# A change to a kernel

A Trainium2 kernel in raw Bass for eight cores. Each change is traced through the code before it is run; then its result is given, and at the end why.

## The inputs

The reference program's inputs, by name, type and shape, before any split over the cores:

~~~text
x: float32 [128, 64, 512]
cond_2048: float32 [128, 512]
L0_cond_coupling: float32 [512, 512]
L0_cond_bias: float32 [512]
L1_cond_W_emb: float32 [512, 1024]
L1_cond_b_emb: float32 [1024]
L1_cond_g_norm: float32 [512]
L1_cond_W_qkv: float32 [512, 1536]
L1_cond_g_q: float32 [32]
L1_cond_g_k: float32 [32]
L1_cond_W_out: float32 [512, 512]
~~~

## The kernel

This version passes the check below. Parts that the changes do not touch are left out, as marked.

~~~python
from contextlib import ExitStack
import numpy as np
import concourse.bass as bass
from concourse import mybir
F32 = mybir.dt.float32
F32R = mybir.dt.float32r
F16 = mybir.dt.float16
I32 = mybir.dt.int32
ALU = mybir.AluOpType
ACT = mybir.ActivationFunctionType
AX = mybir.AxisListType
CORES = 8
P = 128
DT, EPSILON, ALPHA, BETA, CLAMP = 0.01, 0.08, 0.7, 0.8, 20.0
HEADS, EPS = 16, 1e-6
STAGES = 4
P_SHIFT = ALPHA / BETA
def rk4_weights():
    q1, q2, q3, q4, p, drive = np.eye(6)
    half = 0.5 * DT
# ... lines 21 to 26 left out
    base = [
        q1 + half * (drive - p),
        q1 + half * (drive - p2),
        q1 + DT * (drive - p3),
        (q2 + 2 * q3 + q4 - q1) / 3.0 + DT / 6.0 * (drive - p4),
    ]
    step = [half, half, DT, DT / 6.0]
    return step, base, p_next
def fhn_attention_program():
    B, T, N = 16, 64, 512
    C = N // P
    CB = C * B
    HALF = CB // 2
    D = N // HEADS
    HG = P // D
    G = HEADS // HG
    HP = HEADS // 2
    TT = P // B
    TILES = T // TT
# ... lines 46 to 52 left out
    STEP, BASE, PNEXT = rk4_weights()
    Q1, Q2, Q3, Q4, PP, DR = range(6)
    STEP_IN = [STEP[3], STEP[0], STEP[1], STEP[2]]
    GAIN = [[float(BASE[s][i] * STEP_IN[i] / STEP[s]) for i in range(4)] for s in range(4)]
    PGAIN = [float(BASE[s][PP] / STEP[s]) for s in range(4)]
    QTOP = [float(PNEXT[i] * STEP_IN[i]) for i in range(4)]
    PTOP = float(PNEXT[PP])
# ... lines 60 to 77 left out
    out = nc.dram_tensor("out", (B, T, N), F32, kind="ExternalOutput").ap()
    x1_scratch = nc.dram_tensor("x1_scratch", (B, T, N), F32, kind="Internal").ap()
    v_scratch = nc.dram_tensor("v_scratch", (B, 2, T, N), F32, kind="Internal").ap()
    with ExitStack() as ctx:
        def sb(name, shape, dt=F32):
            return ctx.enter_context(nc.sbuf_tensor(name, shape, dt))
        def sem(name):
# ... lines 85 to 92 stand in the diff
        ps_sumsq = psum[:, 4, 0:1]
        ps_qkv = [psum[:, 5 + n, :] for n in range(3)]
        ps_shift, ps_gain = (psum[:, 5 + n, 0:CB].rearrange("p (c b) -> p c b", b=B) for n in range(2))
        ps_O, ps_oT, ps_Y = [psum[:, 0, :], psum[:, 6, :]], psum[:, 1, :], psum[:, 7, :]
        ps_S = psum[:, 2:4, :].rearrange("p a n -> p (a n)")
        ps_PT = psum[:, 4:6, :].rearrange("p a n -> p (a n)")
        ident = sb("ident", [P, P])
        ident_16 = sb("ident_16", [P, P], F16)
        ones = sb("ones", [P, P])
        minus_half = sb("minus_half", [P, 1])
        coup_f32 = sb("coup_f32", [P, C, N])
        coup_hi = sb("coup_hi", [P, C, N], F16)
        coup_lo = sb("coup_lo", [P, C, N], F16)
# ... lines 106 to 122 left out
        scale = sb("scale", [P, 1])
        unscale = sb("unscale", [P, 1])
        q_scale = sb("q_scale", [P, STAGES])
        sq_scale = sb("sq_scale", [P, STAGES])
        q_limit = sb("q_limit", [P, 2])
        p_limit = sb("p_limit", [P, 2])
# ... lines 129 to 135 stand in the diff
        tanh_first = sb("tanh_first", [P, C, B], F16)
# ... lines 137 to 152 stand in the diff
        x1_tile = [sb(f"x1_tile{k}", [P, C, B, TT]) for k in range(2)]
        x1_sq = sb("x1_sq", [P, C, P])
        x1_sq_sum = sb("x1_sq_sum", [P, P])
        mean_sq = sb("mean_sq", [P, 1])
# ... lines 157 to 161 left out
        x1_row = sb("x1_row", [P, N])
# ... lines 163 to 195 left out
        ident_zero, ident_ready, ones_ready, half_ready, zeros_ready = (
            sem(n) for n in ("ident_zero", "ident_ready", "ones_ready", "half_ready", "zeros_ready"))
        max_ready1, maxT_ready, row_max_ready, max_spread, scale_step, scale_ready, scalars_ready = (
            sem(n) for n in ("max_ready1", "maxT_ready", "row_max_ready", "max_spread", "scale_step", "scale_ready",
                             "scalars_ready"))
        coup_hi_ready, coup_lo_ready, bias_ready = sem("coup_hi_ready"), sem("coup_lo_ready"), sem("bias_ready")
        emb_done, emb_step, emb_ready = sem("emb_done"), sem("emb_step"), sem("emb_ready")
        wqkv_hi_ready, wqkv_lo_ready = sem("wqkv_hi_ready"), sem("wqkv_lo_ready")
        wout_hi_ready, wout_lo_ready = sem("wout_hi_ready"), sem("wout_lo_ready")
# ... lines 205 to 219 stand in the diff
        x1_turned, x1_row_ready, qkv_done, shift_rows_ready = (
            sem(n) for n in ("x1_turned", "x1_row_ready", "qkv_done", "shift_rows_ready"))
        qk_scaled, v_scaled, qk_row_ready, v_row_ready = (
            sem(n) for n in ("qk_scaled", "v_scaled", "qk_row_ready", "v_row_ready"))
        x1_stored, v_stored = sem("x1_stored"), sem("v_stored")
        qk_sq_ready, qk_sum_ready, head_eps_ready, head_rms_ready, qk_normed = (
            sem(n) for n in ("qk_sq_ready", "qk_sum_ready", "head_eps_ready", "head_rms_ready", "qk_normed"))
        qk_turned, QT_ready, KT_ready = sem("qk_turned"), sem("QT_ready"), sem("KT_ready")
        v_loaded, x1_loaded, y_stored = (
            [sem(f"{n}{k}") for k in range(2)] for n in ("v_loaded", "x1_loaded", "y_stored"))
        KT_diag_act, KT_diag_dve, S_ready, max_ready, shifted_ready, probs_ready = (
            sem(n) for n in ("KT_diag_act", "KT_diag_dve", "S_ready", "max_ready", "shifted_ready", "probs_ready"))
        sum_ready, rcp_ready, PT_ready, PT_copied, O_ready, o_ready, oT_ready = (
            sem(n) for n in ("sum_ready", "rcp_ready", "PT_ready", "PT_copied", "O_ready", "o_ready", "oT_ready"))
        oT_hi_ready, oT_lo_ready, Y_ready, Y_copied, resid_ready, y_ready = (
            sem(n) for n in ("oT_hi_ready", "oT_lo_ready", "Y_ready", "Y_copied", "resid_ready", "y_ready"))
        def x_wait(eng, t):
            eng.wait_ge(x_in[t * XCH // T], 16)
        def tanh_of(n):
            return tanh_f32[n % 2] if n % STAGES else tanh_step[n // STAGES % 2]
        def stage_in(n):
            return q_first if n == 0 else stage_out[(n - 1) % STAGES]
        LAST = TILES - 1
        def halves_before(d):
            return sum(PRODUCT_HALVES[slot % 4] for slot in range(d))
        def at(slot):
            return [(tile, slot - SLOTS * (tile + 1)) for tile in range(LAST) if 0 <= slot - SLOTS * (tile + 1) < LASTS]
        def x1_flat(tile):
            return x1_tile[tile % 2][:, :, :, :].rearrange("p c b t -> p c (b t)")
        def by_step(a):
            return a.rearrange("p (b t) -> p b t", t=TT)
        def to_steps(a):
            return a.unsqueeze(2).to_broadcast([P, B, TT])
        def one_in_two(a, e):
# ... lines 254 to 268 stand in the diff
        PART_PIECES = C * N // PIECE
        WQKV_AT, WOUT_AT = 5, 66
        GAINS_AT, DIAG_ZERO_AT = [54, 55], [169, 173]
        WQKV_LO_AT = [7 + k for k in range(len(QKV_PIECES))]
# ... lines 273 to 328 left out
        def _(pe):
            def background(slot):
                if EMB_AT <= slot < EMB_AT + 2 * C * C // EMB_PER_SLOT:
                    if slot == EMB_AT:
                        pe.wait_ge(wemb_in, 16)
                    for j in range(EMB_PER_SLOT):
                        chunk, k = divmod((slot - EMB_AT) * EMB_PER_SLOT + j, C)
                        to = (ps_shift, ps_gain)[chunk // C][:, chunk % C, :]
                        chunk = (chunk + C) % (2 * C)
                        mm = pe.matmul(to, wemb_f32[:, k, chunk * P:(chunk + 1) * P], cond_sb[:, k, :],
                                       start=(k == 0), stop=(k == C - 1))
                        if k == C - 1:
                            mm.then_inc(emb_done, 1)
                for tile, i in [(-1, slot - SHIFT_AT + QKV_AT)] + at(slot):
                    if tile >= 0 and i in SUMSQ_AT:
                        sum_squares(tile, [c for c in range(C) if SUMSQ_AT[c] == i])
                    if tile >= 0 and i == TURN_AT:
# ... lines 346 to 352 stand in the diff
                if tile:
                    pe.wait_ge(x1_row_ready, 2 * tile)
                for c in chunks:
                    pe.wait_ge(x1_sq_ready, C * tile + c + 1)
                    mm = pe.matmul(ps_sumsq, x1_sq[:, c, :], ones[:, 0:1], start=(c == 0), stop=(c == C - 1))
                    if c == C - 1:
                        mm.then_inc(sumsq_ready, 1)
            def turn(tile):
                pe.wait_ge(mean_ready, tile + 1)
                for c in range(C):
                    mm = pe.transpose(ps_tile[:, c * P:(c + 1) * P], x1_flat(tile)[:, c, :], ident[:, :])
                    if c == C - 1:
                        mm.then_inc(x1_turned, 1)
            def turn_qk(tile, part, groups, bank):
                for g in groups:
                    if g == 0:
# ... lines 369 to 376 stand in the diff
            def project(run, lo, hi):
                tile = run - 1
                for j in range(lo // 2, (hi + 1) // 2):
                    part, r = divmod(j, PRODUCTS)
                    n0, n1 = (max(lo, 2 * j) - 2 * j) * N // 2, (min(hi, 2 * j + 2) - 2 * j) * N // 2
                    x_hi, x_lo = xg_hi[run % 2], xg_lo[run % 2]
                    a, w = ((x_hi, wqkv_hi), (x_hi, wqkv_lo), (x_lo, wqkv_hi))[r // C]
                    c = r % C
                    first = part == (1 if tile == LAST else 0)
                    if first and r < C:
                        pe.wait_ge(xg_hi_ready, C * run + c + 1)
                    if first and r >= 2 * C:
                        pe.wait_ge(xg_lo_ready, C * run + c + 1)
                    if r == 0:
                        if run == 0:
                            pe.wait_ge((emb_ready, emb_step, emb_step)[part], 1)
                            pe.wait_ge(wqkv_hi_ready, PART_PIECES * (part + 1))
                        elif run == 1:
# ... lines 395 to 400 stand in the diff
                        pe.wait_ge(wqkv_lo_ready, PART_PIECES * (part + 1))
                    mm = pe.matmul(ps_qkv[part][:, n0:n1], a[:, c, :], w[:, c, part * N + n0:part * N + n1],
                                   start=(r == 0), stop=(r == PRODUCTS - 1))
                    if r == PRODUCTS - 1 and n1 == N:
# ... lines 405 to 438 stand in the diff
            pe.wait_ge(row_max_ready, 1)
            pe.wait_ge(ones_ready, 1)
            pe.matmul(psum[:, 7, 0:1], ones[0:1, :], max_row[0:1, P:P + 1], start=True, stop=True).then_inc(max_spread, 1)
            for n in range(INST):
                couple(n)
                background(n)
            for slot in range(INST, INST + LASTS):
                background(slot)
            project(LAST + 1, 2 * PRODUCTS, 2 * (PRODUCTS + C))
            pe.wait_ge(x1_row_ready, 2 * LAST)
            pe.wait_ge(x1_sq_summed, 1)
            pe.matmul(ps_sumsq, x1_sq_sum[:, :], ones[:, 0:1], start=True, stop=True).then_inc(sumsq_ready, 1)
            project(LAST + 1, 2 * (PRODUCTS + C), 4 * PRODUCTS)
            project(LAST + 1, 0, 2 * PRODUCTS)
            turn(LAST)
            project(LAST + 1, 4 * PRODUCTS, 6 * PRODUCTS)
            turn_qk(LAST, 1, range(G), ps_qkv[1])
            turn_qk(LAST, 0, range(G // 2), ps_qkv[0])
            pe.wait_ge(KT_ready, 2 * TILES)
            turn_qk(LAST, 0, range(G // 2, G), ps_qkv[1])
            def scores(i):
                pe.wait_ge(QT_ready, 2 * TILES)
                pe.wait_ge(KT_diag_act, i + 1)
                pe.wait_ge(KT_diag_dve, i + 1)
                for g in range(G):
                    if i and g % (G // 2) == 0:
                        pe.wait_ge(shifted_ready, 2 * i - 1 + g // (G // 2))
                    for b in range(2):
                        mm = pe.matmul(ps_S[b * T:(b + 1) * T, g * HG * T:(g + 1) * HG * T],
# ... lines 468 to 471 left out
            def transpose_probs(i):
                pe.wait_ge(probs_ready, 2 * i + 2)
                for hp in range(HP):
                    mm = pe.transpose(ps_PT[:, hp * P:(hp + 1) * P],
                                      probs[:, 2 * hp:2 * hp + 2, :].rearrange("p h k -> p (h k)"), ident[:, :])
                mm.then_inc(PT_ready, 1)
            def attend(i):
# ... lines 479 to 482 left out
                for hp in range(HP):
                    for b in range(2):
                        mm = pe.matmul(ps_O[i % 2][b * T:(b + 1) * T, hp * 2 * D:(hp + 1) * 2 * D],
# ... lines 486 to 488 left out
            def transpose_o(i):
# ... lines 490 to 492 left out
                for c in range(C):
                    mm = pe.transpose(ps_oT[:, c * P:(c + 1) * P], o_row[:, c * P:(c + 1) * P], ident[:, :])
                mm.then_inc(oT_ready, 1)
            def project_out(i, groups):
                for j in groups:
# ... lines 498 to 504 left out
                    for c in range(C):
                        mm = pe.matmul(ps_Y, a[:, c, :], w[:, c, :], start=(j == 0 and c == 0), stop=(j == 2 and c == C - 1))
# ... lines 507 to 527 left out
        def _(act):
            to_q = [act.alloc_register(f"to_q{s}") for s in range(STAGES)]
            to_sq = [act.alloc_register(f"to_sq{s}") for s in range(STAGES)]
            def background(slot):
                if WQKV_AT <= slot < WQKV_AT + len(QKV_PIECES):
                    c, j = QKV_PIECES[slot - WQKV_AT]
                    cols = slice(j * PIECE, (j + 1) * PIECE)
# ... lines 535 to 537 left out
                if WOUT_AT <= slot < WOUT_AT + len(OUT_PIECES):
                    c, j = OUT_PIECES[slot - WOUT_AT]
                    cols = slice(j * PIECE, (j + 1) * PIECE)
# ... lines 541 to 546 left out
                if slot in SHIFT_COPY_AT:
                    j = SHIFT_COPY_AT.index(slot)
                    part, half = divmod(j, 2)
# ... lines 550 to 552 left out
                for tile, i in at(slot):
                    for c in (c for c in range(C) if SQ_AT[c] == i):
                        act.wait_ge(x1_ready, TT * (tile + 1))
                        if tile:
                            act.wait_ge(sumsq_ready, tile)
                        act.activation(x1_sq[:, c, :], x1_flat(tile)[:, c, :], ACT.Square).then_inc(x1_sq_ready, 1)
                    for c in (c for c in range(C) if HI_AT[c] == i):
                        split_xg(tile, c)
                    if i in ROW_AT:
                        copy_x1_row(tile, ROW_AT.index(i))
# ... lines 563 to 571 stand in the diff
                        act.wait_ge(rms_col_ready, tile + 1)
                        if tile:
                            act.wait_ge(qk_turned, 2 * tile)
                        act.activation(qk_row[:, j * PIECE:(j + 1) * PIECE], ps_qkv[part][:, half * PIECE:(half + 1) * PIECE],
                                       ACT.Copy, scale=rms_col[:, 0:1]).then_inc(qk_scaled, 1)
                    if i in V_COPY_AT:
                        e = V_COPY_AT.index(i)
# ... lines 579 to 590 left out
            def keep_qk(tile, part, bank, halves=range(2)):
                steps = slice(tile * TT, (tile + 1) * TT)
                act.wait_ge(qk_turned, 2 * tile + (part if tile < LAST else 1 - part) + 1)
                if tile == 0:
                    act.wait_ge(gqk_ready, 1)
                    act.wait_ge(wqkv_lo_ready, len(QKV_PIECES))
                for k in halves:
                    turned = bank[:, k * PIECE:(k + 1) * PIECE].rearrange("p (g b t) -> p g b t", g=G // 2, t=TT)
                    for g in range(G // 2):
                        if part == 0:
                            o = act.activation(QT_parts[k][:, g, :, steps], turned[:, g, :, :], ACT.Copy, scale=gqk_col[:, 0:1])
                        else:
                            o = act.activation(KT[:, k * G // 2 + g, :, steps], turned[:, g, :, :], ACT.Copy)
                    o.then_inc((QT_ready, KT_ready)[part], 1)
            def split_xg(tile, c):
                act.wait_ge(xg_ready, C * tile + c + 1)
                if tile:
                    act.wait_ge(qkv_done, 3 * tile)
                act.activation(xg_hi[(tile + 1) % 2][:, c, :], xg[:, c, :], ACT.Copy).then_inc(xg_hi_ready, 1)
            def copy_x1_row(tile, half):
                cols = slice(half * PIECE, (half + 1) * PIECE)
                act.wait_ge(x1_turned, tile + 1)
                if tile:
                    act.wait_ge(x1_stored, 16 * tile)
                act.activation(x1_row[:, cols], ps_tile[:, cols], ACT.Copy).then_inc(x1_row_ready, 1)
            def split_p(t):
# ... lines 617 to 628 stand in the diff
                    act.wait_ge(moved_ready, t - 1)
                for h in range(2):
                    half = slice(h * HALF, (h + 1) * HALF)
                    act.wait_ge(input_ready, 2 * n + h + 1)
                    act.activation(tanh_of(n)[:, half], stage_in(n)[:, half], ACT.Tanh, scale=to_q[s]).then_inc(tanh_f32_ready, 1)
            act.wait_ge(scale_ready, 1)
            for c in range(C):
                act.activation(coup_hi[:, c, :], coup_f32[:, c, :], ACT.Copy, scale=scale[:, 0:1]).then_inc(coup_hi_ready, 1)
            act.wait_ge(scalars_ready, 1)
            for n in range(INST):
                t, s = divmod(n, STAGES)
                if t == 0:
# ... lines 641 to 651 stand in the diff
                    act.wait_ge(zeros_ready, 3)
                    act.wait_ge(KT_ready, 2 * TILES)
                if i >= 2:
                    act.wait_ge(S_ready, 2 * i - 2)
                for h in range(HG // 2):
                    r = slice(h * D, (h + 1) * D)
                    o = act.activation(KT_diag[i % 2][r, :, :, h, :], KT[r, :, 2 * i:2 * i + 2, :], ACT.Copy)
# ... lines 659 to 714 left out
        def _(dve):
            stt = dve.scalar_tensor_tensor
            def mean_square(tile):
                dve.wait_ge(sumsq_ready, tile + 1)
                if tile:
                    dve.wait_ge(rms_col_ready, tile)
                dve.tensor_scalar(mean_sq[:, :], ps_sumsq, 1.0 / N, EPS, ALU.mult, ALU.add).then_inc(mean_ready, 1)
            def sum_heads(tile, j):
                heads = slice(j * HEADS // 2, (j + 1) * HEADS // 2)
                dve.wait_ge(qk_sq_ready, 4 * tile + j + 1)
                if tile:
                    dve.wait_ge(head_eps_ready, 4 * (tile - 1) + j + 1)
                dve.tensor_reduce(head_sum[:, heads], qk_sq[:, j % 2, :].rearrange("p (h d) -> p h d", d=D), AX.X, ALU.add).then_inc(qk_sum_ready, 1)
            def background(slot):
                if slot in GS_AT:
                    scale_and_shift(GS_AT.index(slot))
                if slot in GAINS_AT:
                    head_gains(GAINS_AT.index(slot))
                for tile, i in at(slot):
                    if i == MEAN_AT:
                        mean_square(tile)
                    for j in (j for j in range(4) if HEAD_SUM_AT[j] == i):
                        sum_heads(tile, j)
# ... lines 738 to 752 left out
            def last_tile():
# ... lines 754 to 768 left out
                for k, part in enumerate((1, 0)):
                    cols = slice(part * N, (part + 1) * N)
# ... lines 771 to 791 left out
            def scale_and_shift(step):
                cols = lambda a: a.unsqueeze(2).to_broadcast([P, C, B])
# ... lines 794 to 802 left out
            def head_gains(step):
                if step == 0:
                    dve.wait_ge(gcols_in, 16 * 2 * HG)
                    dve.tensor_tensor(gqk_col[:, :], gq_col[:, :], gk_col[:, :], ALU.mult).then_inc(gqk_step, 1)
                else:
                    dve.wait_ge(gqk_step, 1)
                    dve.tensor_scalar(gqk_col[:, :], gqk_col[:, :], float(D) * float(D) ** -0.5, None, ALU.mult).then_inc(gqk_ready, 1)
            def gather(n, h):
# ... lines 811 to 840 stand in the diff
                if n == 0:
# ... lines 842 to 913 stand in the diff
                tanh_change(n, 1)
                find_own(n)
                add_to_p(t, 3)
                find_known(n)
                clip_p(t)
            def find_scale():
# ... lines 920 to 934 left out
                then(dve.tensor_copy(exponent[:, :], psum[:, 7, 0:1]))
                then(dve.tensor_scalar(bits(exponent), bits(exponent), 0xFF * one, None, ALU.bitwise_and))
                then(dve.tensor_scalar(bits(exponent), bits(exponent), float((127 - 30) * one), float((127 + 50) * one), ALU.max, ALU.min))
                dve.tensor_scalar(bits(scale), bits(exponent), -1.0, float((127 + 14 + 127) * one), ALU.mult, ALU.add).then_inc(scale_ready, 1)
                then(dve.tensor_scalar(bits(unscale), bits(exponent), float(-14 * one), None, ALU.add))
                dve.wait_ge(scale_ready, 1)
                dve.wait_ge(cond_in, 16)
                flat = cond_sb[:, :, :].rearrange("p c b -> p (c b)")
# ... lines 943 to 948 stand in the diff
                    dve.wait_ge(coup_hi_ready, c + 1)
                    stt(coup_lo[:, c, :], coup_f32[:, c, :], scale[:, 0:1], coup_hi[:, c, :], ALU.mult, ALU.subtract).then_inc(coup_lo_ready, 1)
            find_scale()
            for n in range(INST):
                (stage0, stage1, stage2, stage3)[n % STAGES](n // STAGES)
                gather(n, 0)
                gather(n, 1)
            clip_q(T)
# ... lines 957 to 986 left out
            def split_oT(i):
                dve.wait_ge(oT_hi_ready, i + 1)
                flat = "p c n -> p (c n)"
# ... lines 990 to 1022 left out
        def _(pool):
# ... lines 1024 to 1029 left out
            def add_drive0(t):
                pool.wait_ge(drive_ready, t + 1)
                pool.wait_ge(p_ready, t + 1)
                pool.tensor_tensor(pd_part[:, 0, :], drive[:, :], p_state[:, :], ALU.subtract).then_inc(pd_ready, 1)
            def find_moved(t):
                pool.wait_ge(tanh_f32_ready, 2 * STAGES * t + 2)
                if t >= 2:
                    pool.wait_ge(moved_used, t - 1)
                pool.tensor_tensor(tanh_moved[:, :, :].rearrange("p c b -> p (c b)"), tanh_step[t % 2][:, :],
                                   tanh_step[(t - 1) % 2][:, :], ALU.subtract).then_inc(moved_ready, 1)
            def add_drive(t):
# ... lines 1041 to 1049 stand in the diff
                pool.tensor_scalar(head_eps[:, h], head_sum[:, h], D * EPS, None, ALU.add).then_inc(head_eps_ready, pieces)
                pool.wait_ge(head_eps_ready, done + pieces)
                if done >= 4:
                    pool.wait_ge(qk_normed, done - 4 + pieces)
# ... lines 1054 to 1067 left out
            def background(slot):
                for hi, lo, f32, pieces, slots, hi_ready, lo_ready in (
                        (wqkv_hi, wqkv_lo, wqkv_f32, QKV_PIECES, WQKV_LO_AT, wqkv_hi_ready, wqkv_lo_ready),
                        (wout_hi, wout_lo, wout_f32, OUT_PIECES, WOUT_LO_AT, wout_hi_ready, wout_lo_ready)):
                    for k in (k for k in range(len(pieces)) if slots[k] == slot):
                        c, j = pieces[k]
                        cols = slice(j * PIECE, (j + 1) * PIECE)
# ... lines 1075 to 1086 left out
                for tile, i in at(slot):
# ... lines 1088 to 1101 left out
                    for j in (j for j in range(4) if QK_ADD_AT[j] == i):
                        cols = slice(j * PIECE, (j + 1) * PIECE)
# ... lines 1104 to 1194 left out
    for core in range(CORES):
        own = slice(core * b, (core + 1) * b)
# ... lines 1197 to 1203 left out
~~~

## The check

Each version is built for the chip and then run in the instruction-level simulator with its race detector on. The run must end, and the outputs must be finite and agree with the reference within bounds. A version can fail by a data race, a semaphore race, a deadlock, NaN or inf, wrong values, a read of memory that it has not written, or a refusal by the build. The simulator fills memory that was never written with NaN and refuses most reads of bytes that still belong to an earlier tile. The race detector takes semaphore waits and drains, with what follows from them, as order. Queue order serves between TensorE's matmuls and transposes, except in the row-tile case below; on another engine it does not order a compute instruction's write after an earlier compute instruction's read, whatever the distance. It also counts as data races, when nothing orders them, two engines on one PSUM bank and 32-partition quadrant, reads included; two matmuls from different row tiles of one tiling mode into one bank and quadrant; and two Pool instructions in which different Q7 cores both read or both write the same 16 partitions, the cores being counted from each operand's start partition. A wait on an engine's compute instruction covers its earlier compute instructions. Most reads of SBUF or PSUM bytes last written under another tensor's name are refused, padding included.

## Change 1, to the kernel above

~~~diff
--- before.py
+++ after.py
@@ -85,8 +85,11 @@
             return ctx.enter_context(nc.semaphore(name))
         psum = ctx.enter_context(nc.psum_tensor("psum", [P, 8, 512], F32))
         ps_couple = [psum[:, 2 * h, 0:HALF] for h in range(2)]
-        ps_issued = psum[:, 1, 0:CB]
-        ps_turn = psum[:, 3, :]
+        ps_issued = psum[:, 2, HALF:HALF + CB]
+        ps_sq = psum[:, 3, 0:CB]
+        ps_own_use = psum[:, 1, :].rearrange("p (k x) -> p k x", x=CB)
+        q1, p_sum, own0 = (ps_own_use[:, k, :] for k in range(3))
+        base = ps_own_use[:, 3:3 + STAGES, :]
         def ps_chunk(chunk):
             return psum[:, 2 * (chunk // 2), (chunk % 2) * B:(chunk % 2 + 1) * B]
         ps_tile = psum[:, 4, :]
@@ -129,7 +132,6 @@
         x_all = sb("x_all", [P, T, CB])
         cond_sb = sb("cond_sb", [P, C, B])
         q_first = sb("q_first", [P, CB])
-        q1 = sb("q1", [P, CB])
         stage_out = [sb(f"stage_out{s}", [P, CB]) for s in range(STAGES)]
         tanh_step = [sb(f"tanh_step{k}", [P, CB]) for k in range(2)]
         tanh_f32 = [sb(f"tanh_f32{k}", [P, CB]) for k in range(2)]
@@ -137,16 +139,15 @@
         tanh_moved = sb("tanh_moved", [P, C, B], F16)
         tanh_delta = sb("tanh_delta", [P, C, B], F16)
         p_state = sb("p_state", [P, CB])
-        p_sum = sb("p_sum", [P, CB])
-        q_sq = sb("q_sq", [P, CB])
         x_scaled = sb("x_scaled", [P, CB])
         drive = sb("drive", [P, CB])
         sq_limit = sb("sq_limit", [P, 1])
         p_part = sb("p_part", [P, STAGES, CB])
         pd_part = sb("pd_part", [P, STAGES, CB])
-        q1_part = sb("q1_part", [P, STAGES, CB])
-        base = sb("base", [P, STAGES, CB])
         own = sb("own", [P, CB])
+        q1_copy = sb("q1_copy", [P, CB])
+        base0 = sb("base0", [P, CB])
+        p_first = sb("p_first", [P, CB])
         known = [sb(f"known{k}", [P, CB]) for k in range(2)]
         gs = sb("gs", [P, C, B])
         shift = sb("shift", [P, C, B])
@@ -205,15 +206,13 @@
         gqk_ready, gqk_step = sem("gqk_ready"), sem("gqk_step")
         input_ready, tanh_f32_ready, tanh_first_ready, delta_ready, coupled = (
             sem(n) for n in ("input_ready", "tanh_f32_ready", "tanh_first_ready", "delta_ready", "coupled"))
-        issued_summed, moved_ready, moved_used, ident_16_ready = (
-            sem(n) for n in ("issued_summed", "moved_ready", "moved_used", "ident_16_ready"))
+        moved_ready, moved_used, ident_16_ready = (sem(n) for n in ("moved_ready", "moved_used", "ident_16_ready"))
         sq_ready, own_ready, base_ready, known_ready = (
             sem(n) for n in ("sq_ready", "own_ready", "base_ready", "known_ready"))
         q1_ready, p_ready, p_part_ready, p_sum_first, p_sum_step = (
             sem(n) for n in ("q1_ready", "p_ready", "p_part_ready", "p_sum_first", "p_sum_step"))
-        x_scaled_ready, drive_ready, pd_ready, q1_part_ready = (
-            sem(n) for n in ("x_scaled_ready", "drive_ready", "pd_ready", "q1_part_ready"))
-        base23_ready, base3_step = sem("base23_ready"), sem("base3_step")
+        x_scaled_ready, drive_ready, pd_ready = (sem(n) for n in ("x_scaled_ready", "drive_ready", "pd_ready"))
+        base2_step, base3_step, q1_copied = sem("base2_step"), sem("base3_step"), sem("q1_copied")
         x1_ready, x1_sq_ready, x1_sq_summed, sumsq_ready, mean_ready, rms_col_ready = (
             sem(n) for n in ("x1_ready", "x1_sq_ready", "x1_sq_summed", "sumsq_ready", "mean_ready", "rms_col_ready"))
         xg_ready, xg_hi_ready, xg_lo_ready = sem("xg_ready"), sem("xg_hi_ready"), sem("xg_lo_ready")
@@ -254,15 +253,15 @@
             return a.rearrange("p (h e d) -> p h e d", e=2, d=D)[:, :, e, :]
         SQ_AT, SUMSQ_AT, MEAN_AT, RMS_AT, TURN_AT, ROW_AT = [2, 2, 3, 3], [4, 5, 5, 5], 6, 7, 7, [9, 10]
         XG_AT, HI_AT, LO_AT = [2, 3, 4, 4], [3, 5, 5, 6], [5, 6, 7, 7]
-        QKV_AT, PRODUCT_HALVES, MOVED_STAGE = 8, [4, 4, 2, 4], 3
+        QKV_AT, PRODUCT_HALVES, MOVED_STAGE = 8, [3, 3, 2, 3], 3
         PRODUCTS = 3 * C
-        QK_COPY_AT, V_COPY_AT = [15, 16, 22, 23], [29, 30]
-        QK_ADD_AT, V_ADD_AT = [16, 17, 23, 24], [31, 32]
-        HEAD_SQ_AT, HEAD_SUM_AT, HEAD_ROOT_AT, HEAD_NORM_AT = [18, 19, 25, 26], [20, 24, 28, 32], [21, 25, 29, 33], [22, 27, 30, 35]
-        QT_AT, KT_AT, QT_COPY_AT, KT_COPY_AT = [29, 29, 31, 31], [37, 37, 39, 39], 32, 40
+        QK_COPY_AT, V_COPY_AT = [17, 18, 26, 27], [34, 35]
+        QK_ADD_AT, V_ADD_AT = [18, 19, 27, 28], [36, 37]
+        HEAD_SQ_AT, HEAD_SUM_AT, HEAD_ROOT_AT, HEAD_NORM_AT = [20, 21, 28, 29], [21, 22, 29, 30], [22, 23, 30, 31], [24, 25, 32, 33]
+        QT_AT, KT_AT, QT_COPY_AT, KT_COPY_AT = [27, 27, 28, 28], [34, 34, 35, 35], 29, 36
         LASTS = KT_COPY_AT + 1
         EMB_AT, EMB_PER_SLOT, GS_AT, SHIFT_HI_AT, SHIFT_LO_AT, SHIFT_AT = 1, 2, [12, 17, 18], [14, 15, 16, 17], [15, 17, 19, 21], 20
-        SHIFT_COPY_AT = [27, 28, 34, 35, 44, 45]
+        SHIFT_COPY_AT = [29, 30, 38, 39, 46, 47]
         PIECE = 256
         QKV_PIECES = [(c, j) for j in range(3 * N // PIECE) for c in range(C)]
         OUT_PIECES = [(c, j) for j in range(N // PIECE) for c in range(C)]
@@ -346,7 +345,7 @@
                         turn(tile)
                     for part, slots in ((0, QT_AT), (1, KT_AT)):
                         if tile >= 0 and i in slots:
-                            turn_qk(tile, part, [g for g in range(G) if slots[g] == i], ps_turn)
+                            turn_qk(tile, part, [g for g in range(G) if slots[g] == i], ps_qkv[0])
                     if QKV_AT <= i and halves_before(i - QKV_AT) < 2 * 3 * PRODUCTS:
                         project(tile + 1, halves_before(i - QKV_AT), min(halves_before(i - QKV_AT + 1), 2 * 3 * PRODUCTS))
             def sum_squares(tile, chunks):
@@ -369,8 +368,6 @@
                         pe.wait_ge(qk_normed, 4 * tile + 2 * (part if tile < LAST else 1 - part) + 2)
                         if part and tile < LAST:
                             pe.wait_ge(QT_ready, 2 * tile + 2)
-                        if part == 0 and 0 < tile < LAST:
-                            pe.wait_ge(KT_ready, 2 * tile)
                     mm = pe.transpose(bank[:, g * P:(g + 1) * P], qk_row[:, part * N + g * P:part * N + (g + 1) * P], ident[:, :])
                     if g == G - 1:
                         mm.then_inc(qk_turned, 1)
@@ -395,6 +392,8 @@
                             pe.wait_ge(shift_rows_ready, 2 * (part + 1))
                         elif part < 2:
                             pe.wait_ge(qk_scaled, len(QK_COPY_AT) * (tile - 1) + 2 * (part + 1))
+                            if part == 0:
+                                pe.wait_ge(KT_ready, 2 * tile)
                         else:
                             pe.wait_ge(v_scaled, 2 * tile)
                     if run == 0 and r == C:
@@ -405,34 +404,32 @@
                         mm.then_inc(qkv_done, 1)
             def couple(n):
                 first, second = range(2), range(2, C)
-                def products(w, x, ks, chunks, anew=False):
+                def products(w, x, ks, chunks, after=None, anew=False):
                     for k in ks:
                         for chunk in chunks:
                             mm = pe.matmul(ps_chunk(chunk), w[:, k, chunk * P:(chunk + 1) * P], x[:, k, :],
                                            start=(anew and k == 0 and chunk % 2 == 0), stop=(k == C - 1), skip_group_check=True)
+                            if after and k == ks[0] and chunk == chunks[0]:
+                                mm._wait_ge(*after)
                     return mm
-                def sum_issued(x, anew=False):
-                    return pe.matmul(ps_issued, ident_16[:, :], x[:, :, :].rearrange("p c b -> p (c b)"),
-                                     start=anew, stop=True, skip_group_check=True)
+                def sum_issued(x):
+                    pe.matmul(ps_issued, ident_16[:, :], x[:, :, :].rearrange("p c b -> p (c b)"), start=False, stop=True, skip_group_check=True)
                 if n == 0:
                     pe.wait_ge(tanh_first_ready, 1)
                     pe.wait_ge(coup_hi_ready, C)
                     products(coup_hi, tanh_first, range(C), range(C), anew=True)
                     pe.wait_ge(ident_16_ready, 1)
-                    sum_issued(tanh_first, anew=True)
+                    sum_issued(tanh_first)
                     pe.wait_ge(coup_lo_ready, C)
                     products(coup_lo, tanh_first, range(C), range(C))
                 pe.wait_ge(input_ready, 2 * n + 2)
                 if n % STAGES == MOVED_STAGE and n > STAGES:
-                    pe.wait_ge(moved_ready, n // STAGES)
-                    products(coup_lo, tanh_moved, range(C), range(C)).then_inc(moved_used, 1)
-                pe.wait_ge(delta_ready, 2 * n + 1)
-                products(coup_hi, tanh_delta, first, first)
-                products(coup_hi, tanh_delta, first, second)
-                pe.wait_ge(delta_ready, 2 * n + 2)
+                    products(coup_lo, tanh_moved, range(C), range(C), after=(moved_ready, n // STAGES)).then_inc(moved_used, 1)
+                products(coup_hi, tanh_delta, first, first, after=(delta_ready, 2 * n + 1))
+                products(coup_hi, tanh_delta, first, second, after=(delta_ready, 2 * n + 2))
                 products(coup_hi, tanh_delta, second, first).then_inc(coupled, 1)
+                sum_issued(tanh_delta)
                 products(coup_hi, tanh_delta, second, second).then_inc(coupled, 1)
-                sum_issued(tanh_delta).then_inc(issued_summed, 1)
             pe.wait_ge(ident_ready, 1)
             pe.wait_ge(max_ready1, C + 1)
             pe.transpose(psum[0:1, 6, 0:P], coup_max[:, C:C + 1], ident[:, :]).then_inc(maxT_ready, 1)
@@ -563,9 +560,9 @@
                     for j in (j for j in range(4) if HEAD_SQ_AT[j] == i):
                         square_heads(tile, j)
                     if i == QT_COPY_AT:
-                        keep_qk(tile, 0, ps_turn)
+                        keep_qk(tile, 0, ps_qkv[0])
                     if i == KT_COPY_AT:
-                        keep_qk(tile, 1, ps_turn)
+                        keep_qk(tile, 1, ps_qkv[0])
                     for j in (j for j in range(4) if QK_COPY_AT[j] == i):
                         part, half = divmod(j, 2)
                         act.wait_ge(qkv_done, 3 * (tile + 1) + part + 1)
@@ -617,12 +614,8 @@
                 act.wait_ge(p_ready, t + 1)
                 for s in range(1, STAGES):
                     act.activation(p_part[:, s, :], p_state[:, :], ACT.Copy, scale=PGAIN[s]).then_inc(p_part_ready, 1)
-            def split_q1(t):
-                act.wait_ge(q1_ready, t + 1)
-                for s in range(2, STAGES):
-                    act.activation(q1_part[:, s, :], q1[:, :], ACT.Copy, scale=GAIN[s][0]).then_inc(q1_part_ready, 1)
             def start_p(t):
-                act.activation(p_sum[:, :], p_state[:, :], ACT.Copy, scale=PTOP).then_inc(p_sum_first, 1)
+                act.activation(p_first[:, :], p_state[:, :], ACT.Copy, scale=PTOP).then_inc(p_sum_first, 1)
             def tanh(n):
                 t, s = divmod(n, STAGES)
                 if s == 0 and t >= 2:
@@ -641,11 +634,10 @@
                     act.reg_load(to_q[s], q_scale[0:1, s:s + 1].bitcast(I32))
                     act.reg_load(to_sq[s], sq_scale[0:1, s:s + 1].bitcast(I32))
                 tanh(n)
-                act.activation(q_sq[:, :], stage_in(n)[:, :], ACT.Square, scale=to_sq[s]).then_inc(sq_ready, 1)
+                act.activation(ps_sq, stage_in(n)[:, :], ACT.Square, scale=to_sq[s]).then_inc(sq_ready, 1)
                 if s == 0:
                     split_p(t)
                     start_p(t)
-                    split_q1(t)
                 background(n)
             def spread_KT(i):
                 if i == 0:
@@ -811,30 +803,30 @@
                 half = slice(h * HALF, (h + 1) * HALF)
                 if h == 0:
                     dve.wait_ge(known_ready, n + 1)
-                dve.wait_ge(coupled, 2 * n + h + 1)
-                dve.tensor_tensor(stage_out[n % STAGES][:, half], ps_couple[h], known[n % 2][:, half], ALU.add).then_inc(input_ready, 1)
-            def clip_q(t):
-                dve.wait_ge(input_ready, 2 * STAGES * t + 2)
-                dve.tensor_scalar(q1[:, :], stage_out[STAGES - 1][:, :], q_limit[:, 0:1], q_limit[:, 1:2],
-                                  ALU.min, ALU.max).then_inc(q1_ready, 1)
+                dve.tensor_tensor(stage_out[n % STAGES][:, half], ps_couple[h], known[n % 2][:, half],
+                                  ALU.add)._wait_ge(coupled, 2 * n + h + 1).then_inc(input_ready, 1)
+            def clip_q(t, to=None):
+                dst, done = (q1, q1_ready) if to is None else to
+                dve.tensor_scalar(dst[:, :], stage_out[STAGES - 1][:, :], q_limit[:, 0:1], q_limit[:, 1:2], ALU.min,
+                                  ALU.max)._wait_ge(input_ready, 2 * STAGES * t + 2).then_inc(done, 1)
             def add_x1(t):
                 tile, k = divmod(t, TT)
-                dve.wait_ge(q1_ready, t + 2)
                 if k == 0 and tile >= 2:
                     dve.wait_ge(x1_turned, tile - 1)
                     dve.wait_ge(x1_sq_ready, C * (tile - 1))
                     dve.wait_ge(xg_ready, C * (tile - 1))
                 stt(x1_tile[tile % 2][:, :, :, k], q1[:, :].rearrange("p (c b) -> p c b", b=B), q_scale[:, 0:1],
-                    x_all[:, t, :].rearrange("p (c b) -> p c b", b=B), ALU.mult, ALU.add).then_inc(x1_ready, 1)
+                    x_all[:, t, :].rearrange("p (c b) -> p c b", b=B), ALU.mult, ALU.add)._wait_ge(q1_ready, t + 2).then_inc(x1_ready, 1)
             def add_to(dst, src, weight, other):
                 return stt(dst, src, weight, other, ALU.mult, ALU.add)
             def add_to_p(t, s):
                 if s == 0:
-                    dve.wait_ge(p_sum_first, t + 1)
+                    dve.wait_ge(q1_ready, t + 1)
+                    add_to(p_sum[:, :], q1[:, :], QTOP[0], p_first[:, :])._wait_ge(p_sum_first, t + 1).then_inc(p_sum_step, 1)
                 else:
-                    dve.wait_ge(p_sum_step, STAGES * t + s)
-                src = q1 if s == 0 else stage_out[s - 1]
-                add_to(p_sum[:, :], src[:, :], QTOP[s], p_sum[:, :]).then_inc(p_sum_step, 1)
+                    dve.wait_ge(input_ready, 2 * (STAGES * t + s) + 2)
+                    add_to(p_sum[:, :], stage_out[s - 1][:, :], QTOP[s],
+                           p_sum[:, :])._wait_ge(p_sum_step, STAGES * t + s).then_inc(p_sum_step, 1)
             def tanh_change(n, h):
                 chunks, half = slice(2 * h, 2 * h + 2), slice(h * HALF, (h + 1) * HALF)
                 by_chunk = lambda a: a.rearrange("p (c b) -> p c b", b=B)
@@ -842,72 +834,66 @@
                     dve.wait_ge(tanh_first_ready, 1)
                     issued = tanh_first[:, chunks, :]
                 else:
-                    if h == 0:
-                        dve.wait_ge(issued_summed, n)
                     issued = by_chunk(ps_issued[:, half])
-                dve.wait_ge(tanh_f32_ready, 2 * n + h + 1)
-                dve.tensor_tensor(tanh_delta[:, chunks, :], by_chunk(tanh_of(n)[:, half]), issued, ALU.subtract).then_inc(delta_ready, 1)
+                dve.tensor_tensor(tanh_delta[:, chunks, :], by_chunk(tanh_of(n)[:, half]), issued,
+                                  ALU.subtract)._wait_ge(tanh_f32_ready, 2 * n + h + 1).then_inc(delta_ready, 1)
+            def find_own(n):
+                stt(own[:, :], ps_sq, -GAIN[n % STAGES][n % STAGES], stage_in(n)[:, :], ALU.add,
+                    ALU.mult)._wait_ge(sq_ready, n + 1).then_inc(own_ready, 1)
             def find_known(n):
                 dve.wait_ge(base_ready, n + 1)
-                dve.wait_ge(own_ready, n + 1)
-                dve.tensor_tensor(known[n % 2][:, :], base[:, n % STAGES, :], own[:, :], ALU.subtract).then_inc(known_ready, 1)
-            def find_own(n):
-                t, s = divmod(n, STAGES)
-                dve.wait_ge(sq_ready, n + 1)
-                if s == 0:
-                    dve.wait_ge(q1_ready, t + 1)
-                    if t == 0:
-                        dve.wait_ge(scalars_ready, 6)
-                    stt(own[:, :], q_sq[:, :], sq_limit[:, 0:1], q1[:, :], ALU.min, ALU.mult).then_inc(own_ready, 1)
-                else:
-                    stt(own[:, :], q_sq[:, :], -GAIN[s][s], stage_out[s - 1][:, :], ALU.add, ALU.mult).then_inc(own_ready, 1)
+                dve.tensor_tensor(known[n % 2][:, :], base[:, n % STAGES, :], own[:, :],
+                                  ALU.subtract)._wait_ge(own_ready, n + 1).then_inc(known_ready, 1)
             def clip_p(t):
-                dve.wait_ge(p_sum_step, STAGES * (t + 1))
-                dve.tensor_scalar(p_state[:, :], p_sum[:, :], p_limit[:, 0:1], p_limit[:, 1:2], ALU.min, ALU.max).then_inc(p_ready, 1)
+                dve.tensor_scalar(p_state[:, :], p_sum[:, :], p_limit[:, 0:1], p_limit[:, 1:2], ALU.min,
+                                  ALU.max)._wait_ge(p_sum_step, STAGES * (t + 1)).then_inc(p_ready, 1)
             def stage0(t):
                 n = STAGES * t
-                background(n)
                 if t:
                     clip_q(t)
+                    clip_q(t, (q1_copy, q1_copied))
                 else:
                     dve.wait_ge(tanh_f32_ready, 2)
                     dve.tensor_copy(tanh_first[:, :, :].rearrange("p c b -> p (c b)"), tanh_of(0)[:, :]).then_inc(tanh_first_ready, 1)
+                background(n)
                 tanh_change(n, 0)
                 tanh_change(n, 1)
-                dve.wait_ge(pd_ready, 2 * t + 1)
                 dve.wait_ge(q1_ready, t + 1)
-                add_to(base[:, 0, :], q1[:, :], GAIN[0][0], pd_part[:, 0, :]).then_inc(base_ready, 1)
-                find_own(n)
-                find_known(n)
+                add_to(base0[:, :], q1[:, :], GAIN[0][0], pd_part[:, 0, :])._wait_ge(pd_ready, 2 * t + 1).then_inc(base_ready, 1)
+                dve.wait_ge(q1_copied, t + 1)
+                if t == 0:
+                    dve.wait_ge(scalars_ready, 6)
+                stt(own0[:, :], ps_sq, sq_limit[:, 0:1], q1_copy[:, :], ALU.min, ALU.mult)._wait_ge(sq_ready, n + 1).then_inc(own_ready, 1)
+                dve.wait_ge(base_ready, n + 1)
+                dve.tensor_tensor(known[n % 2][:, :], base0[:, :], own0[:, :], ALU.subtract)._wait_ge(own_ready, n + 1).then_inc(known_ready, 1)
             def stage1(t):
                 n = STAGES * t + 1
                 if t:
                     add_x1(t - 1)
-                add_to_p(t, 0)
                 background(n)
                 tanh_change(n, 0)
                 tanh_change(n, 1)
                 find_own(n)
-                dve.wait_ge(pd_ready, 2 * t + 2)
-                add_to(base[:, 1, :], q1[:, :], GAIN[1][0], pd_part[:, 1, :]).then_inc(base_ready, 1)
+                add_to(base[:, 1, :], q1[:, :], GAIN[1][0], pd_part[:, 1, :])._wait_ge(pd_ready, 2 * t + 2).then_inc(base_ready, 1)
+                add_to_p(t, 0)
                 find_known(n)
+                add_to(base[:, 2, :], q1[:, :], GAIN[2][0], pd_part[:, 2, :]).then_inc(base2_step, 1)
             def stage2(t):
                 n = STAGES * t + 2
                 dve.wait_ge(input_ready, 2 * n)
-                dve.wait_ge(base23_ready, t + 1)
-                add_to(base[:, 2, :], stage_out[0][:, :], GAIN[2][1], base[:, 2, :]).then_inc(base_ready, 1)
+                add_to(base[:, 2, :], stage_out[0][:, :], GAIN[2][1], base[:, 2, :])._wait_ge(base2_step, t + 1).then_inc(base_ready, 1)
                 add_to_p(t, 1)
                 background(n)
                 tanh_change(n, 0)
                 tanh_change(n, 1)
                 find_own(n)
-                add_to(base[:, 3, :], stage_out[0][:, :], GAIN[3][1], base[:, 3, :]).then_inc(base3_step, 1)
+                add_to(base[:, 3, :], q1[:, :], GAIN[3][0], pd_part[:, 3, :]).then_inc(base3_step, 1)
                 find_known(n)
+                add_to(base[:, 3, :], stage_out[0][:, :], GAIN[3][1], base[:, 3, :])._wait_ge(base3_step, 2 * t + 1).then_inc(base3_step, 1)
             def stage3(t):
                 n = STAGES * t + 3
                 dve.wait_ge(input_ready, 2 * n)
-                dve.wait_ge(base3_step, t + 1)
-                add_to(base[:, 3, :], stage_out[1][:, :], GAIN[3][2], base[:, 3, :]).then_inc(base_ready, 1)
+                add_to(base[:, 3, :], stage_out[1][:, :], GAIN[3][2], base[:, 3, :])._wait_ge(base3_step, 2 * t + 2).then_inc(base_ready, 1)
                 add_to_p(t, 2)
                 background(n)
                 tanh_change(n, 0)
@@ -943,6 +929,7 @@
                 dve.tensor_scalar(p_state[:, :], flat, -P_SHIFT, scale[:, 0:1], ALU.add, ALU.mult).then_inc(p_ready, 1)
                 dve.tensor_scalar(q_first[:, :], flat, scale[:, 0:1], 1.0 / STEP_IN[0], ALU.mult, ALU.mult).then_inc(input_ready, 2)
                 dve.tensor_scalar(q1[:, :], flat, scale[:, 0:1], 1.0 / STEP_IN[0], ALU.mult, ALU.mult).then_inc(q1_ready, 1)
+                dve.tensor_scalar(q1_copy[:, :], flat, scale[:, 0:1], 1.0 / STEP_IN[0], ALU.mult, ALU.mult).then_inc(q1_copied, 1)
                 dve.wait_ge(cols_in, 48)
                 dve.tensor_scalar(bias_s[:, :], bias_col[:, :], -P_SHIFT, scale[:, 0:1], ALU.add, ALU.mult).then_inc(bias_ready, 1)
                 for c in range(C):
@@ -1041,9 +1028,6 @@
                 pool.wait_ge(p_part_ready, 3 * t + 3)
                 pool.tensor_tensor(pd_part[:, 1:STAGES, :], p_part[:, 1:STAGES, :],
                                    drive[:, :].unsqueeze(1).to_broadcast([P, STAGES - 1, CB]), ALU.add).then_inc(pd_ready, 1)
-                pool.wait_ge(pd_ready, 2 * t + 2)
-                pool.wait_ge(q1_part_ready, 2 * t + 2)
-                pool.tensor_tensor(base[:, 2:STAGES, :], q1_part[:, 2:STAGES, :], pd_part[:, 2:STAGES, :], ALU.add).then_inc(base23_ready, 1)
             def head_roots(done, first, heads, pieces):
                 h = slice(first, first + heads)
                 pool.wait_ge(qk_sum_ready, done + pieces)
~~~

### Trace

**Step 1. Hunks in order.**
- PSUM map: `ps_issued` moves from bank 1 to bank 2, columns 32 to 95. `ps_turn` goes. `ps_sq` takes bank 3. `q1`, `p_sum`, `own0` and `base` take seven 64-column slots of bank 1.
- SBUF: `q1`, `p_sum`, `q_sq`, `q1_part` and `base` go; `q1_copy`, `base0` and `p_first` come.
- Semaphores: `issued_summed`, `q1_part_ready` and `base23_ready` go; `base2_step` and `q1_copied` come.
- Schedule: `PRODUCT_HALVES` becomes `[3, 3, 2, 3]`; the copy, norm and turn slots move.
- PE: tile turns use `ps_qkv[0]` (bank 5). The `KT_ready` wait moves from `turn_qk` to `project`. `couple` attaches its waits to matmuls, and `sum_issued` never starts a group.
- ACT: `keep_qk` reads bank 5, `split_q1` goes, `start_p` writes `p_first`, Square writes `ps_sq`.
- DVE: the stage functions are rewritten around PSUM operands, with attached waits.
- `find_scale` also writes `q1_copy`. Pool loses its base addition.

**Step 2. Are the new DVE operands legal?** C=4, B=16, so CB=64 and HALF=32; bank 1 holds 8 × 64 fp32. The PSUM page of the Trainium skill allows one PSUM tensor input per VectorE instruction.
- `base0`: `q1` PSUM, `pd_part` SBUF.
- `own0`: `ps_sq` PSUM, `q1_copy` SBUF.
- stage 0 `known`: `base0` SBUF, `own0` PSUM.
- `add_to_p(t, 0)`: `q1` PSUM, `p_first` SBUF; for later s, `stage_out` SBUF and `p_sum` PSUM.
- `find_known`: `base` PSUM, `own` SBUF.
- `tanh_change`: `tanh_of(n)` SBUF, `ps_issued` PSUM.

Each has one PSUM input, and every PSUM output is fp32. Pool no longer touches `base`, and SBUF use shrinks.

**Step 3. Does bank 1 have a second user in the loop?** ACT now writes `p_first`, and `split_q1` is gone. `ps_chunk` reaches banks 0 and 2 only. Bank 1 is DVE's during the loop; `ps_oT` uses it in the attention phase, whose waits are partly left out.

**Step 4. Do the DVE counts match?** `base_ready` rises once per stage, so `n + 1` holds. `base3_step` rises twice in stage 2, matching `2 * t + 1` and `2 * t + 2`. `base2_step` rises once per t. `q1_copied` starts at 1 from `find_scale`, then rises with each clip, matching `t + 1`. `add_to_p(t, 2)` waits for 8t+6, which is `gather(4t+1, 1)` given the initial 2, the write of `stage_out[1]`. `clip_q(t)` overwrites `q1` after `input_ready` 8t+2, set by a gather behind every earlier reader of `q1`. These agree.

**Step 5. Bank 3.** Could Square(n+1) overwrite or collide with DVE's read of `ps_sq` for n? `tanh(n+1)` needs `input_ready` from `gather(n, ...)`, which waits `known_ready`, which needs `own_ready` from the reader. ACT's write follows the read.

**Step 6. Does `sum_issued` without a start land on clean bits?** At n=0, `anew and k == 0 and chunk % 2 == 0` starts chunk 2 in bank 2, clearing the bits of the whole bank. `sum_issued` follows on PE, finds columns 32 to 95 clear and overwrites. Later calls accumulate. Correct.

**Step 7. Bank 2 in an ordinary stage.** In n=1, DVE reads `ps_issued` twice and raises `delta_ready` to 3, then 4. PE's `first, first` products write bank 0 after 3. The `first, second` products write bank 2 `after=(delta_ready, 2 * n + 2)`, which is 4, so both reads are over. The sum and the last products precede the second `coupled`. `gather(1, 1)` waits for it before reading bank 2, and the next `tanh_change` is behind that gather. This replaces `issued_summed`.

**Step 8. Bank 2 in a moved stage.** Take n=7 (t=1): `n % STAGES == MOVED_STAGE and n > STAGES`. PE passes `pe.wait_ge(input_ready, 2 * n + 2)` at 16, set by `gather(6, 1)`. It then issues `products(coup_lo, tanh_moved, range(C), range(C), after=(moved_ready, n // STAGES))`. For k=0 the chunks are 0, 1 (bank 0), then 2, 3 (bank 2).

Meanwhile DVE goes from `gather(6, 1)` into `stage3(1)` and runs `tanh_change(7, 0)` and `(7, 1)`. Those read `by_chunk(ps_issued[:, half])` in bank 2, on all 128 partitions, after `tanh_f32_ready` 15 and 16.

Does anything order the two? The `delta_ready` waits sit on products that come after the moved ones. `moved_ready` 1 comes from `find_moved(1)`, which waits for `tanh_f32_ready` 10, the tanh of n=4, not n=7. The call site is left out, but no printed wait of `find_moved` leads to DVE's stage 7 reads. In the other direction, `tanh_change` waits only on ACT's tanh, which waits on `input_ready`, not on these matmuls.

Before, `ps_issued` was in bank 1, which the moved products never wrote. Now PE writes and DVE reads one bank in all four quadrants, unordered, and disjoint columns do not help. The pair recurs at n=11, 15 and on.

**Step 9. Does the odd `PRODUCT_HALVES` split a first product?** The running sums are 0, 3, 6, 8, 11, 14, 17, 19, 22, 25. Each part has 24 halves. The slot covering 22 to 25 ends inside j=12, which is part 1, r=0. Columns 0 to 255 get `start=(r == 0)`; in the next slot columns 256 to 511 of the same bank also get a start. The PSUM page says a first matmul clears the bits of its whole bank and quadrants. So r=1 overwrites columns 0 to 255 and their r=0 product is lost. The old `[4, 4, 2, 4]` never split a product. This is a fault in part 1, and its first case is run 0 at slot 29, after n=7.

**Step 10. The turn through bank 5.** Part 0 ends in slot 16 and is copied at 17 and 18; the QT turns at 27 wait for `qk_normed`. The KT turns at 34 and 35 wait for `QT_ready`. The next run starts at i=8, which is 40 on this tile's clock (32 slots per tile), and part 0 waits `KT_ready`, copied at 36. The order holds without a cycle.

**Step 11. Weighing.** Two faults stand. The bank 2 conflict of step 8 is met at stage 7 and rests on missing order, not on timing. The lost product of step 9 has its first case only at slot 29. A builder check on two starts in one bank is conceivable, but no printed line shows one. The forecast is a data race on PSUM bank 2, between the moved products and the reads of `ps_issued`.

Verdict before the run: it fails with a data race (chance of passing: 6 in 100).

### Result

The version failed with a data race.

~~~text
PsumBankConflict: PSUM bank conflict (core 0): DVE READ(psum) and the earlier PE WRITE(psum) both use PSUM bank 2, partitions 0-31, and nothing orders them: the earlier instruction is PE instruction #182 and engine DVE is only synchronized with PE instructions through #164.
Prior Instruction I-358 :  PE Matmult out=[dt.float32@psum_set+1040:[[4096, 128], [1, 16]]] in=[dt.float16@tanh_moved_set+48:[[64, 128], [1, 16]], dt.float16@coup_lo_set+1920:[[2048, 128], [1, 128]]] start_tensor_calc=False stop_tensor_calc=True tile_size=(128, 128) tile_position=(0, 0)  update:S[moved_used]++1
Current Instruction I-9671 : DVE TensorTensor wait:S[tanh_f32_ready]>=15 out=[dt.float16@tanh_delta_set:[[64, 128], [1, 32]]] in=[dt.float32@tanh_f321_set:[[64, 128], [1, 32]], dt.float32@psum_set+1056:[[4096, 128], [1, 32]]] op=AluOpType.subtract  update:S[delta_ready]++1
~~~

## Trying a fix

Step 8 found it. PE #182, updating `moved_used`, writes chunk 3 at psum+1040; the DVE read at psum+1056 with `tanh_f32_ready` 15 is n=7's first half. Chunks 2 and 3 must follow `delta_ready` `2 * n + 2`. Step 9's split start, in `PRODUCT_HALVES`, is mended too.

~~~diff
--- before.py
+++ after.py
@@ -254,5 +254,5 @@
         SQ_AT, SUMSQ_AT, MEAN_AT, RMS_AT, TURN_AT, ROW_AT = [2, 2, 3, 3], [4, 5, 5, 5], 6, 7, 7, [9, 10]
         XG_AT, HI_AT, LO_AT = [2, 3, 4, 4], [3, 5, 5, 6], [5, 6, 7, 7]
-        QKV_AT, PRODUCT_HALVES, MOVED_STAGE = 8, [3, 3, 2, 3], 3
+        QKV_AT, PRODUCT_HALVES, MOVED_STAGE = 8, [2, 4, 2, 3], 3
         PRODUCTS = 3 * C
         QK_COPY_AT, V_COPY_AT = [17, 18, 26, 27], [34, 35]
@@ -424,8 +424,11 @@
                     products(coup_lo, tanh_first, range(C), range(C))
                 pe.wait_ge(input_ready, 2 * n + 2)
-                if n % STAGES == MOVED_STAGE and n > STAGES:
-                    products(coup_lo, tanh_moved, range(C), range(C), after=(moved_ready, n // STAGES)).then_inc(moved_used, 1)
+                moved = n % STAGES == MOVED_STAGE and n > STAGES
+                if moved:
+                    products(coup_lo, tanh_moved, range(C), first, after=(moved_ready, n // STAGES))
                 products(coup_hi, tanh_delta, first, first, after=(delta_ready, 2 * n + 1))
                 products(coup_hi, tanh_delta, first, second, after=(delta_ready, 2 * n + 2))
+                if moved:
+                    products(coup_lo, tanh_moved, range(C), second).then_inc(moved_used, 1)
                 products(coup_hi, tanh_delta, second, first).then_inc(coupled, 1)
                 sum_issued(tanh_delta)
~~~

Every bank 2 write of a moved stage now follows both reads of `ps_issued`, and `moved_used` still rises once, before `coupled`. The pattern `[2, 4, 2, 3]` keeps 11 halves per four slots, passes 24 and 48 on whole products, and finishes the parts in the same slots. DVE's reads wait for none of these products, so no cycle arises. The remaining risk is a hidden fault in later tiles, in the moved turn slots or left-out waits. Chance of passing: 80 in 100.

The patched version deadlocked.

~~~text
DeadlockException: Deadlock detected!
simulate(): machine quiescent with 43 timeline(s) still parked — deadlock:
  core 0 I-10950: parked on SemWait { wait: SyncWait { sync_type: semaphore, id: 139, ant_name: Some("tanh_f32_ready"), wait_mode: sem_ge_imm, wait_value: Some(199), wait_reg: None }, receive_overhead_ns: 7 }
  core 0 I-10951: parked on DeviceAcquire { device: Engine { engine: DVE, component: WAIT_STAGE }, role: OTHER, parts: DeviceParts { mask: 65535, mode: 0 } }
  core 0 I-10952: parked on DeviceAcquire { device: Engine { engine: DVE, component: WAIT_STAGE }, role: OTHER, parts: DeviceParts { mask: 65535, mode: 0 } }
  core 0 I-10953: parked on DeviceAcquire { device: Engine { engine: DVE, component: WAIT_STAGE }, role: OTHER, parts: DeviceParts { mask: 65535, mode: 0 } }
[cut]
~~~

### A second try, on top of the first

The first fault is gone and the run gets past it; another that it hid now shows. The message, cut after four lines, parks DVE on `tanh_f32_ready` 199, the first half of n=99. `gather(98, 0)` precedes that in DVE's program, so ACT is likely stuck in `background(98)`, where tile 1 is at i=34, slot `V_COPY_AT[0]`. The change sets `V_ADD_AT` to `[36, 37]` but `KT_COPY_AT` to 36, so `LASTS` is 37 and `at` admits only i up to 36. Tile 0's second V addition never runs; before, `LASTS` was 41 and the addition at 32. Tile 1's V copy likely waits on that piece or its store, in left-out lines. `LASTS` must cover every per-tile list. All other printed slots end by 36. Raising it keeps the change's schedule.

~~~diff
--- before.py
+++ after.py
@@ -260,5 +260,5 @@
         HEAD_SQ_AT, HEAD_SUM_AT, HEAD_ROOT_AT, HEAD_NORM_AT = [20, 21, 28, 29], [21, 22, 29, 30], [22, 23, 30, 31], [24, 25, 32, 33]
         QT_AT, KT_AT, QT_COPY_AT, KT_COPY_AT = [27, 27, 28, 28], [34, 34, 35, 35], 29, 36
-        LASTS = KT_COPY_AT + 1
+        LASTS = max(KT_COPY_AT, V_ADD_AT[-1]) + 1
         EMB_AT, EMB_PER_SLOT, GS_AT, SHIFT_HI_AT, SHIFT_LO_AT, SHIFT_AT = 1, 2, [12, 17, 18], [14, 15, 16, 17], [15, 17, 19, 21], 20
         SHIFT_COPY_AT = [29, 30, 38, 39, 46, 47]
~~~

`LASTS` becomes 38, so i=37 runs for every tile in `range(LAST)`; tile 6 reaches it at slot 261, within the slots after INST. The V addition then follows the copy at 35 and completes its count before the next tile's copy at 34. At i=37 the next tile is at i=5, and `at` lists the older tile first, so no wait turns round. The risk is a further hidden fault in tiles 2 to 7 or the attention phase. Chance of passing: 84 in 100.

The patched version passed the check.

The run confirms both mends together; it was not on a chip. The patch cures the fault. Given up: in moved stages, chunks 2 and 3 no longer precede `delta_ready`. No run tested `[2, 4, 2, 3]` alone. "All other printed slots end by 36" holds only for the per-tile lists: `SHIFT_COPY_AT` reaches 47. What ACT waits on was guessed from left-out lines; slots 98 and 261 rest on the trace's unprinted 32 per tile.

## Why change 1 failed

By the check's rule, two engines on one PSUM bank and 32-partition quadrant need an order between them, reads included and at disjoint columns. The passing kernel kept `ps_issued` in bank 1, which the moved products never wrote.

The second fault's rule is that work looked up through `at` runs only for i below `LASTS`, which therefore has to exceed the last slot of every per-tile list.

A chip would be harmed where the two accesses overlap: the Trainium skill's PSUM page measured a TensorE write against a VectorE read of one bank and quadrant, disjoint columns included, as `PSUM_COLLISION` with wrong data. This kernel was not run on one.

The trace in hindsight. The forecast was right, and step 8 decided it. It noted that the `find_moved` call site is left out; the message confirms that nothing orders the pair.

Step 11, "Two faults stand", is short by at least one: it missed that `at` stops at 36 while `V_ADD_AT` is `[36, 37]`. The lines using `V_ADD_AT` are left out, but raising `LASTS` to 38 was the only edit between the deadlock and the pass.

Step 9's lost product recounts correctly (halves 22 to 25, part 1 beginning at 24) but no run showed it. The patched version removes the split through `[2, 4, 2, 3]`. Step 10 takes 32 slots per tile, a value not printed.

To carry over. When a PSUM operand moves into a bank that matmuls write, list every matmul group that writes that bank, conditional ones included, and find for each the wait that orders it with the other engine's reads, even at disjoint columns. When slot lists move, recheck every bound derived from only one of them.
